# A change to a kernel

A Trainium2 kernel in raw Bass for eight cores. Each change is traced through the code before it is run; then its result is given, and at the end why.

## The inputs

The reference program's inputs, by name, type and shape, before any split over the cores:

~~~text
x: float32 [8, 64, 256, 4]
x_txt: int32 [8, 77]
L0_tok_Wq_w: float32 [64, 64]
L0_tok_Wq_b: float32 [64]
L0_tok_Wk_w: float32 [64, 64]
L0_tok_Wk_b: float32 [64]
L0_tok_Wv_w: float32 [64, 64]
L0_tok_Wv_b: float32 [64]
L0_tok_w_bias: float32 [256, 256]
L0_tok_out_w: float32 [256, 256]
L0_tok_out_b: float32 [256]
L0_tok_ln_g: float32 [256]
L0_tok_ln_b: float32 [256]
L0_tok_local_mask: bool [256, 256]
L0_txt_emb_table: float32 [50257, 64]
L0_txt_conv_w: float32 [3, 64, 64]
L0_txt_conv_b: float32 [64]
L0_txt_spos0: float32 [64, 64]
L0_txt_spos1: float32 [64, 64]
L0_attn_q_proj_weight: float32 [256, 256]
L0_attn_k_proj_weight: float32 [256, 256]
L0_attn_v_proj_weight: float32 [256, 256]
L0_attn_o_proj_weight: float32 [256, 256]
L0_ffn_w_gate: int32 [768, 256]
L0_ffn_w_up: int32 [768, 256]
L0_ffn_w_down: int32 [256, 768]
~~~

## The kernel

This version passes the check below. Parts that the changes do not touch are left out, as marked.

~~~python
from contextlib import ExitStack
import numpy as np
import concourse.bass as bass
from concourse import mybir
CORES = 8
F, L, H4 = 64, 256, 4
MODEL = H4 * F
T = 77
S = L + T
HEADS, HD = 16, 16
HIDDEN = 768
P = 128
CH = MODEL // P
HC = HIDDEN // P
TILES = [(0, P), (P, P), (2 * P, T)]
QT = S // 3
QTE = QT + QT % 2
QW = [S, S - P, T]
QOFF = [0, S, 2 * S - P]
PW = sum(QW)
SB = -(-S // 32)
EPS = 1e-5
MASKED = -1e30
HSCALE = 0.5
WARM, WARM_NORM, WARM_FFN = (3, 3, 2), (6, 2), 7
HPAIRS = HEADS // 2
STK = 64
GROUPS = HEADS // 4
BIG = 256.0
BY_TENSOR = (0, 1)
FIRST = {1: [("W", 0, 0), ("W", 0, 1), ("W", 1, 0), ("W", 1, 1)], 6: [("F", 2, 0)], 7: [("V", 1, 0)]}
BETWEEN = {3: [("W", 2, 0)], 5: [("V", 0, 1), ("V", 0, 2)], 7: [("V", 1, 1), ("V", 1, 2)]}
AFTER = {3: [("W", 2, 1)], 4: [("V", 0, 0)]}
def _step(i):
    units = [("T", i - 2, 0)] if i >= 2 else []
    units += [("M", i, 1)] + FIRST.get(i, []) + [("X", i - 1, 0)]
    if i >= 2:
        units += [("T", i - 2, 1)]
    units += BETWEEN.get(i, [])
    if i + 1 < HPAIRS:
        units += [("M", i + 1, 0)]
    return units + AFTER.get(i, [])
UNITS = [("P", 1, 0), ("Q", 0, 0), ("K", 0, 0), ("Q", 1, 0), ("K", 1, 0), ("M", 0, 0), ("M", 0, 1), ("M", 1, 0),
         ("P", 1, 1), ("P", 1, 2)]
# ... lines 45 to 48 left out
def place(unit):
    kind, pr, f = unit
    if kind == "P":
        return (0, 3)[pr]
    if kind == "M":
        return 1 if f else (0, 2)[pr % 2]
    return (2, 0)[(pr + f + (pr == HPAIRS - 1)) % 2]
def read_out(unit):
    kind, pr, f = unit
    return {"P": ("low_ready", 2 * pr + 2), "M": ("row_max", 2 * pr + f + 1),
            "T": ("exp_done", 3 * pr + 2 * f + 1)}[kind]
FFN_ORDER = (2, 0, 1)
def build(nc, x_mix, x_flat, tokens, pos, wkvq, wbt, maskt, outw, rows3,
          emb, convw, spos, wqkv_t, wo_t, select, fourth, shift_rows, wgu, wd, out):
    f32, bf16, f16 = mybir.dt.float32, mybir.dt.bfloat16, mybir.dt.float16
    i32, u8 = mybir.dt.int32, mybir.dt.uint8
    ALU, ACT, AX = mybir.AluOpType, mybir.ActivationFunctionType, mybir.AxisListType
    ctx = ExitStack()
    with ctx:
        def sb(name, shape, dt=f32):
            return ctx.enter_context(nc.sbuf_tensor(name, shape, dt))
# ... lines 70 to 77 left out
        tok_sb = sb("tok_sb", [T, 1], i32)
        pos_sb = sb("pos_sb", [T, F])
        emb_sb = sb("emb_sb", [T, F])
        conv_sb = sb("conv_sb", [F + 1, 3, F])
        spos_sb = sb("spos_sb", [P, F])
        xcT = sb("xcT", [F + 1, T + 2])
# ... lines 84 to 87 left out
        selT = sb("selT", [P, T])
        xs = sb("xs", [P, 2, 2, P])
        xf = sb("xf", [P, 2, MODEL])
        xfb = sb("xfb", [P, 2, MODEL])
        wkvq_sb = sb("wkvq_sb", [P, 5 * F + 1])
        pick = sb("pick", [P, P], bf16)
        bias_parts = sb("bias_parts", [P, 2 * F], bf16)
# ... lines 95 to 97 left out
        mask_sb = sb("mask_sb", [P, 2, L], u8)
        wbm = sb("wbm", [P, 2, L])
        ew = sb("ew", [P, 2, L])
        outw_sb = sb("outw_sb", [P, CH, MODEL])
        rows_sb = sb("rows_sb", [P, 3, MODEL])
# ... lines 103 to 111 left out
        st_f, mv_f, ve_f, rs_f = sb("st_f", [P, 3, 6]), sb("mv_f", [P, 3, 2]), sb("ve_f", [P, 3]), sb("rs_f", [P, 3])
        wqkv_sb = sb("wqkv_sb", [P, 3, CH, MODEL])
        wo_sb = sb("wo_sb", [P, 2, MODEL])
        sel_sb = sb("sel_sb", [P, 4, 4, P], f16)
        shift_sb = sb("shift_sb", [P, 1])
        xln = sb("xln", [P, 3, MODEL])
        xlnT = sb("xlnT", [P, CH, S])
        q_hi, q_lo, k_hi, k_lo = (sb(n, [P, CH, S], f16) for n in ("q_hi", "q_lo", "k_hi", "k_lo"))
        QS = sb("QS", [P, HPAIRS, S + S % 2], f16)
        KS = sb("KS", [P, HPAIRS, S + S % 2], f16)
        V = sb("V", [P, 3, HEADS, 2 * HD])
# ... lines 123 to 137 left out
        hTl = sb("hTl", [P, HC, S], f16)
        ost = sb("ost", [P, 3, MODEL])
        wgu_sb = sb("wgu_sb", [P, 2, CH, HIDDEN], f16)
        wd_sb = sb("wd_sb", [P, HC, MODEL], f16)
        turned_rows = nc.dram_tensor("stack_rows", (2, 2, P, 4, S), f16).ap()
        ones = nc.const_aps.tensor(1.0, [P, 512], bf16)
        PAIRS = [ctx.enter_context(nc.psum_tensor(f"banks{i}", [P, 1024], f32)) for i in range(4)]
        bank = [PAIRS[i // 2][:, 512 * (i % 2):512 * (i % 2) + 512] for i in range(8)]
        VALUES = (bank[0][:, 0:MODEL], bank[1][:, 0:MODEL], bank[7][:, 0:MODEL])
        RES = (bank[2][:, 0:MODEL], bank[5][:, 0:MODEL], bank[6][:, 0:MODEL])
        def stack_bank(u):
            return (bank[2:4], bank[4:6])[u[1]]["QK".index(u[0])]
        WV = (bank[7], bank[7], bank[3], bank[4])
        MAXIMA = bank[6][:, 0:3 * QTE // 2].bitcast(f16)
        XFT = (bank[7], bank[4], bank[3])
        DEN = ((bank[5], bank[6]), (bank[0], bank[1]))
        NUM = (bank[7], bank[2])
        ROWS = (slice(0, F), slice(F, P))
        def by_head(a):
            return a.rearrange("p (q r d) -> p r q d", q=2, r=2)
        def keys_values(t, kv):
            return PAIRS[t].rearrange("p (r z q w d) -> p r z q w d", r=2, z=2, q=2, w=2)[:, :, 0, :, kv, :]
        LAST = (slice(0, P), slice(P, S))
        STACK_ROWS = (slice(P // 2, P), slice(0, P))
        MIX_AT, ATT_AT = (0, 2), (1, 3, 4)
        STEPS = ((0, 1), (1, 3), (3, 5))
        LAST_BLOCKS = ((2 * P // 32, SB), (0, 2 * P // 32))
        GATE_UP = (bank[0:2], bank[4:6])
        DOWN = (bank[2], bank[3], bank[6])
        XT = bank[3:6]
        names = """loaded_tok loaded_x loaded_x_rest loaded_wkvq loaded_wb loaded_mask xfb_ready loaded_text loaded_xf loaded_rows
        loaded_outw loaded_qkv loaded_sel loaded_shift loaded_wo loaded_ffw consts_ready mask_consts zeros_ready gathered
        dve_consts picked bias_split half_bias mix_consts ew_ready
        kv_mm q_mm ek_ready ekv_ready tq_ready sg_ready den_mm num_mm den_inverse gate_by_den y_ready mixout_mm
        mix_bn mix_aggr mix_gain eps_ready rstd_ready resid_ready text_step text_shifted text_tr text_mm text_act
        att_bn att_aggr att_applied
        xt_tr xt_copied xt_copied_last qk_mm high_ready low_ready stack_mm first_queries stacked
        v_mm v_ready row_max_mm row_max maxima_ready
        mt_tr shifted st_mm exp_done selected pv_mm sums_turned sums_inverted weighed joined oproj_mm resid_kept
        ffn_bn ffn_aggr ffn_eps ffn_rstd ffn_applied fxt_tr
        fx_hi fx_lo gate_mm up_mm tanh_done a_ready h_ready h_hi h_lo h_last h_hi_last h_lo_last
        down_mm final_ready out_stored""".split()
        names += ["fourth_rows", "rows_out_0", "rows_out_1", "stacks_2", "stacks_4", "stacks_6"]
        s = {n: ctx.enter_context(nc.semaphore(n)) for n in names}
        block = ctx.enter_context(nc.Block())
        @block.sync
        def _(sp):
            def load(dst, src, name):
                sp.dma_start(dst, src).then_inc(s[name], 16)
            load(xs[:, 0, :, :], x_mix[:, 0, :, :], "loaded_x")
            load(xs[:, 1, :, :], x_mix[:, 1, :, :], "loaded_x_rest")
            load(mask_sb[:, :, :], maskt, "loaded_mask")
            load(pos_sb[:, :], pos, "loaded_text")
            load(conv_sb[:, :, :], convw, "loaded_text")
            load(rows_sb[:, :, :], rows3, "loaded_rows")
            load(xf[:, :, :], x_flat, "loaded_xf")
            load(outw_sb[:, :, :], outw, "loaded_outw")
            load(spos_sb[:, :], spos, "loaded_text")
            load(shift_sb[:, :], shift_rows, "loaded_shift")
            for c in range(2):
                rows = STACK_ROWS[c]
                for qk in range(2):
                    load(turned_rows[c, qk, rows, 3, :], fourth[qk, rows, :], "fourth_rows")
            sp.wait_ge(s["gathered"], 16)
            load(wqkv_sb[:, :, :, :], wqkv_t, "loaded_qkv")
            load(sel_sb[:, :, :, :], select, "loaded_sel")
            load(wo_sb[:, :, :], wo_t, "loaded_wo")
            def rows_out(c):
                rows = STACK_ROWS[c]
                count = rows.stop - rows.start
                for halved, parts in (("high_ready", ((q_hi, slice(0, 2), 2), (k_hi, slice(0, 4, 2), 2))),
                                      ("low_ready", ((q_lo, slice(2, 3), 1), (k_lo, slice(1, 2), 1)))):
                    for qk, (src, slots, n) in enumerate(parts):
                        sp.wait_ge(s[halved], 2 * c + qk + 1)
                        sp.dma_start(turned_rows[c, qk, rows, slots, :],
                                     src[rows, c, :].unsqueeze(1).to_broadcast([count, n, S])) \
                            .then_inc(s[f"rows_out_{c}"], 16)
            def stacks_in(c, pr):
                sp.wait_ge(s["fourth_rows"], 64)
                sp.wait_ge(s[f"rows_out_{c}"], 64)
                row = 2 * HD * (pr % 4)
                for qk, stack in enumerate((QS, KS)):
                    sp.dma_start(stack[:, pr:pr + 2, 0:S],
                                 turned_rows[c, qk, row:row + 4 * HD, :, :].rearrange("(r i) s w -> (i s) r w", r=2)) \
                        .then_inc(s[f"stacks_{pr}"], 16)
            rows_out(0)
            stacks_in(0, 2)
            rows_out(1)
            stacks_in(1, 4)
            stacks_in(1, 6)
            sp.wait_ge(s["final_ready"], 2)
            sp.dma_start(out[0:2 * P, :].rearrange("(t p) m -> p t m", t=2), ost[:, 0:2, :]) \
                .then_inc(s["out_stored"], 16)
            sp.wait_ge(s["final_ready"], 3)
            sp.dma_start(out[2 * P:S, :], ost[0:T, 2, :]).then_inc(s["out_stored"], 16)
            sp.wait_ge(s["out_stored"], 32)
        @block.gpsimd
        def _(pool):
            g = nc.gpsimd
            g.memset(ident[:, :], 0.0).then_inc(s["consts_ready"], 1)
            g.memset(ident_h[:, :], 0.0).then_inc(s["consts_ready"], 1)
            pool.wait_ge(s["consts_ready"], 2)
            for m in (ident, ident_h):
                g.affine_select(out=m[:, :], in_=m[:, :], compare_op=ALU.not_equal, fill=1.0, base=0,
                                pattern=[[-1, P]], channel_multiplier=1).then_inc(s["consts_ready"], 1)
            g.memset(nhalf[:, :], -0.5)
            g.memset(half[:, :], 0.5).then_inc(s["consts_ready"], 1)
            g.memset(eye[:, :, :], 0.0).then_inc(s["mask_consts"], 1)
            g.memset(causal[:, :, :], 0.0).then_inc(s["mask_consts"], 1)
            pool.wait_ge(s["mask_consts"], 2)
            for r in ROWS:
                g.affine_select(out=eye[r, :, :], in_=eye[r, :, :], compare_op=ALU.not_equal, fill=1.0, base=0,
                                pattern=[[F, 2], [-1, QT]], channel_multiplier=1).then_inc(s["mask_consts"], 1)
                g.affine_select(out=causal[r, :, :], in_=causal[r, :, :], compare_op=ALU.is_ge, fill=MASKED, base=0,
                                pattern=[[F, 2], [-1, QT]], channel_multiplier=1).then_inc(s["mask_consts"], 1)
            pool.wait_ge(s["mask_consts"], 6)
            pool.wait_ge(s["loaded_tok"], 16)
            g.indirect_dma_start(emb_sb[:, :], None, emb, bass.IndirectOffsetOnAxis(tok_sb[:, 0:1], 0)) \
                .then_inc(s["gathered"], 16)
            g.memset(V[:, :, :, :], 0.0).then_inc(s["zeros_ready"], 1)
            pool.wait_ge(s["zeros_ready"], 1)
# ... lines 259 to 261 left out
            def biased_input(t):
                pool.wait_ge(s["loaded_xf"], 16)
                pool.wait_ge(s["loaded_rows"], 16)
                g.tensor_tensor(xfb[:, t, :], xf[:, t, :], rows_sb[:, 0, :], ALU.add).then_inc(s["xfb_ready"], 1)
            def gate(t, c):
                pool.wait_ge(s["den_inverse"], CH * t + c + 1)
                r = slice(P * t, P * t + P)
                g.tensor_tensor(gd[:, c, r], rden[:, c, r], sg[:, c, r], ALU.mult).then_inc(s["gate_by_den"], 1)
            def inverse_roots(n):
                pool.wait_ge(s["eps_ready"], n + 1)
                a, b = STEPS[n]
                g.tensor_tensor(rs_x[:, a:b], ve_x[:, a:b], nhalf[:, 0:b - a], ALU.pow).then_inc(s["rstd_ready"], 1)
            def ffn_inverse_root(t, count):
                rows = TILES[t][1]
                pool.wait_ge(s["ffn_eps"], count)
                g.tensor_tensor(rs_f[0:rows, t:t + 1], ve_f[0:rows, t:t + 1], nhalf[0:rows, 0:1], ALU.pow) \
                    .then_inc(s["ffn_rstd"], 1)
# ... lines 279 to 285 left out
            inverse_roots(0)
            pool.wait_ge(s["text_step"], 2)
            g.tensor_tensor(selx[:, :, :], resid[0:T, 2, :].rearrange("p (k w f) -> p k w f", k=2, w=2)[:, :, 0, :],
                            smx[:, :].unsqueeze(2).to_broadcast([T, 2, F]), ALU.subtract).then_inc(s["text_shifted"], 1)
            pool.dma_start(wgu_sb[:, :, :, :], wgu).then_inc(s["loaded_ffw"], 16)
            inverse_roots(1)
            pool.dma_start(wd_sb[:, :, :], wd).then_inc(s["loaded_ffw"], 16)
            inverse_roots(2)
            def split_max(pr):
                pool.wait_ge(s["row_max"], 2 * pr + 2)
                if pr >= 2:
                    pool.wait_ge(s["mt_tr"], pr - 1)
                m = mx[0:QT, pr, :, :]
                hi, lo = (mhl[0:QT, pr % 2, :, :].rearrange("p t (e w) -> p t e w", e=2)[:, :, :, 3 + 4 * n]
                          for n in range(2))
                g.tensor_scalar(hi, m, -1.0 / BIG, None, ALU.mult).then_inc(s["maxima_ready"], 1)
                pool.wait_ge(s["maxima_ready"], 3 * pr + 1)
                g.tensor_scalar(mbig[0:QT, :, :], hi, BIG, None, ALU.mult).then_inc(s["maxima_ready"], 1)
                pool.wait_ge(s["maxima_ready"], 3 * pr + 2)
                g.tensor_tensor(lo, m, mbig[0:QT, :, :], ALU.add).then_inc(s["maxima_ready"], 1)
            for u in UNITS:
                kind, pr, f = u
                if kind == "M" and f == 1:
                    split_max(pr)
                if kind != "T":
                    continue
                for kt in ((0,), (1, 2))[f]:
                    rows = TILES[kt][1]
                    pool.wait_ge(s["exp_done"], 3 * pr + kt + 1)
                    blk = probs[0:rows, pr, :, QOFF[kt]:QOFF[kt] + rows]
                    g.affine_select(out=blk, in_=blk, compare_op=ALU.is_ge, fill=0.0, base=0,
                                    pattern=[[0, 2], [1, rows]], channel_multiplier=-1).then_inc(s["selected"], 1)
            for n, t in enumerate(FFN_ORDER):
                ffn_inverse_root(t, n + 1)
            for c in range(HC - 1):
                pool.wait_ge(s["h_hi"], c + 1)
                g.tensor_tensor(hTl[:, c, :], hh[:, c % 2, :], hTh[:, c, :], ALU.subtract).then_inc(s["h_lo"], 1)
        @block.scalar
        def _(act):
            a = nc.scalar
            act.dma_start(tok_sb[:, :], tokens).then_inc(s["loaded_tok"], 16)
            act.dma_start(wkvq_sb[:, :], wkvq).then_inc(s["loaded_wkvq"], 16)
            act.dma_start(wb_sb[:, :, :], wbt).then_inc(s["loaded_wb"], 16)
            a.activation(wake[0:1, :], ones[0:1, 0:1], ACT.Exp).then_inc(s["ew_ready"], 1)
            act.wait_ge(s["loaded_wkvq"], 16)
            a.copy(bias_parts[:, :], wkvq_sb[:, 3 * F:5 * F]).then_inc(s["bias_split"], 1)
            a.activation(half_bq[:, :], wkvq_sb[:, 5 * F:5 * F + 1], ACT.Copy, scale=0.5).then_inc(s["half_bias"], 1)
            for t in range(2):
                act.wait_ge(s["kv_mm"], t + 1)
                a.activation(by_head(ekv[:, t, 1, :]), keys_values(t, 0), ACT.Exp) \
                    .then_inc(s["ek_ready"], 1)
            act.wait_ge(s["mix_consts"], 1)
            a.activation(ew[:, :, :], wbm[:, :, :], ACT.Exp).then_inc(s["ew_ready"], 1)
            act.wait_ge(s["q_mm"], 1)
            act.wait_ge(s["half_bias"], 1)
            a.activation(tq[:, :, :], bank[4].rearrange("p (c l) -> p c l", c=CH), ACT.Tanh,
                         bias=half_bq[:, 0:1], scale=0.5) \
                .then_inc(s["tq_ready"], 1)
            act.wait_ge(s["consts_ready"], 5)
            act.wait_ge(s["tq_ready"], 1)
            a.activation(sg[:, :, :], tq[:, :, :], ACT.Identity, bias=half[:, 0:1], scale=0.5) \
                .then_inc(s["sg_ready"], 1)
            act.wait_ge(s["loaded_shift"], 16)
            act.wait_ge(s["text_tr"], 1)
            act.wait_ge(s["dve_consts"], 2)
            a.copy(xcT[0:F, 2:T + 2], bank[5][0:F, 0:T]).then_inc(s["text_act"], 1)
            text = resid[0:T, 2, :].rearrange("p (k w f) -> p k w f", k=2, w=2)
            act.wait_ge(s["text_mm"], 1)
            a.copy(text[:, 1, 0, :], bank[6][0:T, 0:F]).then_inc(s["text_act"], 1)
            act.wait_ge(s["text_shifted"], 1)
            a.activation(selx[:, :, :], selx[:, :, :], ACT.Exp).then_inc(s["text_act"], 1)
            act.wait_ge(s["text_tr"], 2)
            a.copy(selT[:, :], bank[5][:, P:P + T]).then_inc(s["text_act"], 1)
            act.wait_ge(s["text_step"], 4)
            act.wait_ge(s["text_mm"], 2)
            for k, src in enumerate((bank[6][0:T, F:2 * F], bank[5][0:T, L:L + F])):
                a.activation(text[:, k, 1, :], src, ACT.Copy, scale=srec[:, k:k + 1]).then_inc(s["text_act"], 1)
            for n in range(2):
                t0, rows = TILES[n]
                act.wait_ge(s["xt_tr"], n + 1)
                a.copy(xlnT[:, :, t0:t0 + rows], XT[n][:, 0:CH * P].rearrange("p (c w) -> p c w", c=CH)[:, :, 0:rows]) \
                    .then_inc(s["xt_copied"], 1)
            def high_halves(pr):
                for qk, dst in enumerate((q_hi, k_hi)):
                    act.wait_ge(s["qk_mm"], 2 * pr + qk + 1)
                    a.copy(dst[:, pr, :], PAIRS[(0, 3)[pr]][:, 512 * qk:512 * qk + S]).then_inc(s["high_ready"], 1)
            def query_stack(pr, src):
                act.wait_ge(s["stack_mm"], 2 * BY_TENSOR.index(pr) + 1)
                a.copy(QS[:, pr, 0:S], src[:, 0:S]).then_inc(s["stacked"], 1)
            def key_stack(pr, src):
                act.wait_ge(s["stack_mm"], 2 * BY_TENSOR.index(pr) + 2)
                a.activation(KS[:, pr, 0:S], src[:, 0:S], ACT.Identity, bias=shift_sb[:, 0:1]).then_inc(s["stacked"], 1)
            def value_copies(t):
                act.wait_ge(s["v_mm"], t + 1)
                rows = TILES[t][1]
                for b in range(2):
                    last = a.copy(V[0:rows, t, :, :].rearrange("p (c b j) w -> p c b j w", b=2, j=4)
                                  [:, :, b, :, HD * b:HD * b + HD],
                                  VALUES[t][0:rows, :].rearrange("p (c b j d) -> p c b j d", b=2, j=4, d=HD)[:, :, b])
                last.then_inc(s["v_ready"], 1)
            high_halves(0)
            act.wait_ge(s["zeros_ready"], 3)
            for u in UNITS:
                kind, pr, f = u
                if kind == "Q" and pr:
# ... lines 391 to 397 left out
                elif kind == "T":
                    pair = PAIRS[place(u)]
                    act.wait_ge(s["st_mm"], 2 * pr + f + 1)
                    for kt in ((0,), (1, 2))[f]:
                        rows, off = TILES[kt][1], (0, 0, QW[1])[kt]
                        a.activation(probs[0:rows, pr, :, QOFF[kt]:QOFF[kt] + QW[kt]],
                                     pair[0:rows, :].rearrange("p (e w) -> p e w", e=2)[:, :, off:off + QW[kt]],
                                     ACT.Exp, scale=HD ** -0.5).then_inc(s["exp_done"], 1)
            for n, t in enumerate(FFN_ORDER):
                t0, rows = TILES[t]
# ... lines 408 to 427 left out
        def _(dve):
# ... lines 429 to 436 left out
            v.memset(mhl[:, :, :, :], 0.0).then_inc(s["dve_consts"], 1)
            bias = wkvq_sb[:, 3 * F:5 * F]
            dve.wait_ge(s["loaded_wkvq"], 16)
            dve.wait_ge(s["bias_split"], 1)
# ... lines 441 to 446 left out
            v.tensor_tensor(bias_parts[F + 32:P, :], bias_rest[F + 32:P, :], bias_parts[F + 32:P, :], ALU.subtract) \
                .then_inc(s["bias_split"], 1)
            dve.wait_ge(s["loaded_wb"], 16)
            dve.wait_ge(s["loaded_mask"], 16)
            v.tensor_tensor(wbm[:, :, :], wb_sb[:, :, :], mask_sb[:, :, :], ALU.mult).then_inc(s["mix_consts"], 1)
            for t in range(2):
                dve.wait_ge(s["ek_ready"], t + 1)
                v.tensor_tensor(by_head(ekv[:, t, 0, :]), by_head(ekv[:, t, 1, :]), keys_values(t, 1), ALU.mult).then_inc(s["ekv_ready"], 1)
            xe_x1 = resid[0:T, 2, :].rearrange("p (k w f) -> p k w f", k=2, w=2)
            def average(t, c):
                r = slice(P * t, P * t + P)
                dve.wait_ge(s["num_mm"], t + 1)
                dve.wait_ge(s["gate_by_den"], CH * t + c + 1)
                v.tensor_tensor(yT[:, c, r], gd[:, c, r], NUM[t][:, P * c:P * c + P], ALU.mult).then_inc(s["y_ready"], 1)
            def invert(t, c):
                dve.wait_ge(s["den_mm"], CH * t + c + 1)
                v.reciprocal(rden[:, c, P * t:P * t + P], DEN[t][c][:, 0:P]) \
                    .then_inc(s["den_inverse"], 1)
            class Norm:
                def __init__(self, name, st, mv, ve, rs):
                    self.name, self.st, self.mv, self.ve, self.rs = name, st, mv, ve, rs
                def sums(self, t, src):
                    rows = TILES[t][1]
                    v.bn_stats(self.st[0:rows, t, :], src).then_inc(s[self.name + "_bn"], 1)
                def moments(self, t, count):
                    rows = TILES[t][1]
                    dve.wait_ge(s[self.name + "_bn"], count)
                    v.bn_aggr(self.mv[0:rows, t, :], self.st[0:rows, t, :]).then_inc(s[self.name + "_aggr"], 1)
                def add_eps(self, t, tiles):
                    rows = TILES[t][1]
                    dve.wait_ge(s[self.name + "_aggr"], tiles)
                    v.tensor_scalar(self.ve[0:rows, t:t + 1], self.mv[0:rows, t, 1:2], EPS, None, ALU.add) \
                        .then_inc(s[self.name + "_eps"], 1)
                def apply(self, t, count, src, dst):
                    rows = TILES[t][1]
                    dve.wait_ge(s[self.name + "_rstd"], count)
                    v.tensor_scalar(dst[0:rows, t, :], src, self.mv[0:rows, t, 0:1], self.rs[0:rows, t:t + 1],
                                    ALU.subtract, ALU.mult).then_inc(s[self.name + "_applied"], 1)
            def mix_sums(t):
                dve.wait_ge(s["mixout_mm"], t + 1)
                v.bn_stats(st_m[:, t, :], bank[3 + t][:, 0:MODEL]).then_inc(s["mix_bn"], 1)
            def mix_moments(t):
                dve.wait_ge(s["mix_bn"], t + 1)
                v.bn_aggr(mv_x[:, MIX_AT[t], :], st_m[:, t, :]).then_inc(s["mix_aggr"], 1)
            def gain(t):
                dve.wait_ge(s["mix_aggr"], t + 1)
                v.scalar_tensor_tensor(out=hg[:, t, :], in0=bank[3 + t][:, 0:MODEL], scalar=mv_x[:, MIX_AT[t], 0:1],
                                       in1=rows_sb[:, 1, :], op0=ALU.subtract, op1=ALU.mult).then_inc(s["mix_gain"], 1)
            def shift(t):
                dve.wait_ge(s["rstd_ready"], t + 1)
                dve.wait_ge(s["mix_gain"], t + 1)
                v.scalar_tensor_tensor(out=resid[:, t, :], in0=hg[:, t, :], scalar=rs_x[:, MIX_AT[t]:MIX_AT[t] + 1],
                                       in1=rows_sb[:, 2, :], op0=ALU.mult, op1=ALU.add).then_inc(s["resid_ready"], 1)
            def att_sums(t):
                rows = TILES[t][1]
                if t < 2:
                    dve.wait_ge(s["resid_ready"], t + 1)
                else:
                    dve.wait_ge(s["text_act"], 6)
                v.bn_stats(st_a[0:rows, t, :], resid[0:rows, t, :]).then_inc(s["att_bn"], 1)
            def att_moments(t):
                rows = TILES[t][1]
                dve.wait_ge(s["att_bn"], t + 1)
                v.bn_aggr(mv_x[0:rows, ATT_AT[t], :], st_a[0:rows, t, :]).then_inc(s["att_aggr"], 1)
            def add_eps(n, mix_count, att_count):
                dve.wait_ge(s["mix_aggr"], mix_count)
                if att_count:
                    dve.wait_ge(s["att_aggr"], att_count)
                a, b = STEPS[n]
                v.tensor_scalar(ve_x[:, a:b], mv_x[:, a:b, 1], EPS, None, ALU.add).then_inc(s["eps_ready"], 1)
            def att_apply(t):
                rows, at = TILES[t][1], ATT_AT[t]
                dve.wait_ge(s["rstd_ready"], 3 if t else 2)
                v.tensor_scalar(xln[0:rows, t, :], resid[0:rows, t, :], mv_x[0:rows, at, 0:1], rs_x[0:rows, at:at + 1],
                                ALU.subtract, ALU.mult).then_inc(s["att_applied"], 1)
            invert(0, 0)
            invert(0, 1)
            average(0, 0)
            dve.wait_ge(s["loaded_text"], 48)
            dve.wait_ge(s["gathered"], 16)
            v.scalar_tensor_tensor(out=xe_x1[:, 0, 0, :], in0=emb_sb[:, :], scalar=float(F) ** 0.5, in1=pos_sb[:, :],
                                   op0=ALU.mult, op1=ALU.add).then_inc(s["text_step"], 1)
            average(0, 1)
# ... lines 530 to 565 left out
            def low_halves(c):
                pair = PAIRS[(0, 3)[c]]
                for qk, (hi, lo) in enumerate(((q_hi, q_lo), (k_hi, k_lo))):
                    dve.wait_ge(s["high_ready"], 2 * c + qk + 1)
                    v.tensor_tensor(lo[:, c, :], pair[:, 512 * qk:512 * qk + S], hi[:, c, :], ALU.subtract) \
                        .then_inc(s["low_ready"], 1)
            def row_max(u, pair):
                _, pr, f = u
                dve.wait_ge(s["row_max_mm"], 2 * pr + f + 1)
                both = pair[0:QT, :].rearrange("p (e w) -> p e w", e=2)
                for t, off in (((0, 0), (1, QT)), ((2, 0),))[f]:
                    last = v.tensor_reduce(mx[0:QT, pr, t, :], both[:, :, off:off + QT * (t + 1)], axis=AX.X,
                                           op=ALU.max)
                last.then_inc(s["row_max"], 1)
            def shift_queries(pr):
                dve.wait_ge(s["mt_tr"], pr + 1)
                q3 = QS[:, pr, 0:S].rearrange("p (t w) -> p t w", t=3)
                v.tensor_tensor(q3, q3, MAXIMA.rearrange("p (t w) -> p t w", t=3)[:, :, 0:QT], ALU.add) \
                    .then_inc(s["shifted"], 1)
            def turn(g):
                dve.wait_ge(s["pv_mm"], g + 1)
                if g >= 2:
                    dve.wait_ge(s["weighed"], g - 1)
                v.transpose(turned[:, g % 2, :, :], WV[g][:, 0:32 * SB].rearrange("p (b c) -> p b c", c=32)) \
                    .then_inc(s["sums_turned"], 1)
            def invert_sums(g):
                dve.wait_ge(s["sums_turned"], g + 1)
                v.reciprocal(inverse[:, g % 2, :], turned[:, g % 2, :, HD * (1 - g % 2)]) \
                    .then_inc(s["sums_inverted"], 1)
            def weigh(g):
                dve.wait_ge(s["sums_inverted"], g + 1)
                b = HD * (g % 2)
                v.tensor_tensor(weighed[:, g // 2, :, b:b + HD], turned[:, g % 2, :, b:b + HD],
                                inverse[:, g % 2, :].unsqueeze(2).to_broadcast([P, SB, HD]), ALU.mult) \
                    .then_inc(s["weighed"], 1)
            def turn_back(c, blocks):
                dve.wait_ge(s["weighed"], 2 * c + 2)
                b0, b1 = blocks
                v.transpose(oh[:, c, 32 * b0:32 * b1].rearrange("p (b c) -> p b c", c=32),
                            weighed[:, c, b0:b1, :]).then_inc(s["joined"], 1)
# ... lines 606 to 635 left out
            def attended(t):
                return RES[t][0:TILES[t][1], :]
            def ffn_sums(t, parts):
                dve.wait_ge(s["oproj_mm"], parts)
                ffn.sums(t, attended(t))
            def low_half(n):
                t0, rows = TILES[FFN_ORDER[n]]
                dve.wait_ge(s["fx_hi"], n + 1)
                v.tensor_tensor(xfl[:, :, t0:t0 + rows],
                                XFT[n][:, 0:CH * P].rearrange("p (c w) -> p c w", c=CH)[:, :, 0:rows],
                                xfh[:, :, t0:t0 + rows], ALU.subtract).then_inc(s["fx_lo"], 1)
            ffn_sums(2, 1)
            ffn.moments(2, 1)
            ffn_sums(0, 2)
            ffn.add_eps(2, 1)
            ffn.moments(0, 2)
            ffn_sums(1, 3)
            ffn.add_eps(0, 2)
            ffn.moments(1, 3)
            ffn.add_eps(1, 3)
            ffn.apply(2, 1, attended(2), xlnf)
            ffn.apply(0, 2, attended(0), xlnf)
            ffn.apply(1, 3, attended(1), xlnf)
            low_half(0)
            low_half(1)
            low_half(2)
            for c in range(HC):
                gate, up = GATE_UP[c % 2]
                dve.wait_ge(s["tanh_done"], c + 1)
                v.scalar_tensor_tensor(out=ag[:, c % 2, :], in0=tg[:, c % 2, :], scalar=1.0, in1=gate[:, 0:S],
                                       op0=ALU.add, op1=ALU.mult).then_inc(s["a_ready"], 1)
                dve.wait_ge(s["a_ready"], c + 1)
                dve.wait_ge(s["up_mm"], c + 1)
                if c >= 2:
                    dve.wait_ge(s["h_lo"], c - 1)
                for n, r in enumerate((slice(0, S),) if c < HC - 1 else LAST):
                    v.scalar_tensor_tensor(out=hh[:, c % 2, r], in0=ag[:, c % 2, r], scalar=HSCALE / (2 * 127.0 ** 2),
                                           in1=up[:, r], op0=ALU.mult, op1=ALU.mult) \
                        .then_inc(s["h_ready" if c < HC - 1 else "h_last"], 1)
            for n, r in enumerate(LAST):
                dve.wait_ge(s["h_hi_last"], n + 1)
                v.tensor_tensor(hTl[:, HC - 1, r], hh[:, (HC - 1) % 2, r], hTh[:, HC - 1, r], ALU.subtract) \
                    .then_inc(s["h_lo_last"], 1)
            for t, (_, rows) in enumerate(TILES):
                dve.wait_ge(s["down_mm"], t + 1)
                v.scalar_tensor_tensor(out=ost[0:rows, t, :], in0=DOWN[t][0:rows, 0:MODEL],
                                       scalar=1.0 / (127.0 * HSCALE), in1=resid[0:rows, t, :],
                                       op0=ALU.mult, op1=ALU.add).then_inc(s["final_ready"], 1)
        @block.tensor
        def _(pe):
            mm, tr = nc.tensor.matmul, nc.tensor.transpose
            def keep_warm(dst, n):
                for _ in range(n):
                    mm(dst, ones[:, 0:P], ones, start=True, stop=True)
            for b, n in zip((7, 6, 3), WARM):
                keep_warm(bank[b], n)
            pe.wait_ge(s["picked"], 3)
            pe.wait_ge(s["loaded_wkvq"], 16)
            for t, name in enumerate(("loaded_x", "loaded_x_rest")):
                pe.wait_ge(s[name], 16)
                for hp in range(2):
                    for r, half_bank in zip(ROWS, bank[2 * t:2 * t + 2]):
                        mm(half_bank[:, P * hp:P * hp + P], xs[r, t, hp, :], wkvq_sb[r, 0:2 * F],
                           start=(hp == 0), stop=False, skip_group_check=True)
            pe.wait_ge(s["bias_split"], 4)
            for t in range(2):
                for half_bank in bank[2 * t:2 * t + 2]:
                    last = mm(half_bank[:, 0:2 * P], pick[:, :],
                              bias_parts[:, :].unsqueeze(1).to_broadcast([P, 2, P]),
                              start=False, stop=True, skip_group_check=True)
                last.then_inc(s["kv_mm"], 1)
            for hp in range(2):
                for r in ROWS:
                    last = mm(bank[4][r, L * hp:L * hp + L].rearrange("p (t l) -> p t l", t=2),
                              wkvq_sb[r, 2 * F:3 * F], xs[r, :, hp, :], start=True, stop=True)
            last.then_inc(s["q_mm"], 1)
            def average(dst, nd, t, c):
                for kt in range(2):
                    last = mm(dst, ekv[:, kt, nd, P * c:P * c + P], ew[:, kt, P * t:P * t + P],
                              start=(kt == 0), stop=(kt == 1))
                return last
            def denominators(t):
                for c in range(CH):
                    average(DEN[t][c][:, 0:P], 1, t, c).then_inc(s["den_mm"], 1)
            def numerators(t):
                for c in range(CH):
                    last = average(NUM[t][:, P * c:P * c + P], 0, t, c)
                last.then_inc(s["num_mm"], 1)
            pe.wait_ge(s["ew_ready"], 2)
            pe.wait_ge(s["ek_ready"], 2)
            denominators(0)
            pe.wait_ge(s["ekv_ready"], 2)
            numerators(0)
            denominators(1)
            numerators(1)
            pe.wait_ge(s["consts_ready"], 4)
            pe.wait_ge(s["text_step"], 1)
            tr(bank[5][0:F, 0:T], resid[0:T, 2, 0:F], ident[0:T, 0:T]).then_inc(s["text_tr"], 1)
            def mixer_out(t):
                pe.wait_ge(s["xfb_ready"], t + 1)
                mm(bank[3 + t][:, 0:MODEL], ident[:, :], xfb[:, t, :], start=True, stop=False)
                for c in range(CH):
                    pe.wait_ge(s["y_ready"], CH * t + c + 1)
                    last = mm(bank[3 + t][:, 0:MODEL], yT[:, c, P * t:P * t + P], outw_sb[:, c, :],
                              start=False, stop=(c == CH - 1))
                last.then_inc(s["mixout_mm"], 1)
            pe.wait_ge(s["loaded_outw"], 16)
            mixer_out(0)
            pe.wait_ge(s["text_act"], 1)
            for tap in range(3):
                last = mm(bank[6][0:T, 0:F], xcT[:, tap:tap + T], conv_sb[:, tap, :], start=(tap == 0), stop=(tap == 2))
            last.then_inc(s["text_mm"], 1)
            pe.wait_ge(s["tq_ready"], 1)
            mixer_out(1)
            pe.wait_ge(s["text_act"], 3)
            tr(bank[5][:, P:P + T], selx[:, :, :].rearrange("p k f -> p (k f)"), ident[0:T, 0:T]) \
                .then_inc(s["text_tr"], 1)
            pe.wait_ge(s["text_act"], 4)
            for k, dst in enumerate((bank[6][0:T, F:2 * F], bank[5][0:T, L:L + F])):
                last = mm(dst, selT[F * k:F * k + F, :], spos_sb[F * k:F * k + F, :], start=True, stop=True)
            last.then_inc(s["text_mm"], 1)
            keep_warm(bank[7], WARM_NORM[0])
            def project(dst, qk, c, t0, cols):
                for kc in range(CH):
                    last = mm(dst[:, t0:t0 + cols], wqkv_sb[:, qk, kc, P * c:P * c + P], xlnT[:, kc, t0:t0 + cols],
                              start=(kc == 0), stop=(kc == CH - 1))
                return last
            def values(t, kc):
                t0, rows = TILES[t]
                dst = VALUES[t]
                last = mm(dst[0:rows, :], xlnT[:, kc, t0:t0 + rows], wqkv_sb[:, 2, kc, :], start=(kc == 0),
                          stop=(kc == CH - 1), skip_group_check=True)
                if kc == CH - 1:
                    last.then_inc(s["v_mm"], 1)
            pe.wait_ge(s["loaded_qkv"], 16)
            def columns(n):
                pe.wait_ge(s["att_applied"], n + 1)
                rows = TILES[n][1]
                for c in range(CH):
                    last = tr(XT[n][:, P * c:P * c + rows], xln[0:rows, n, P * c:P * c + P], ident[0:rows, 0:rows])
                last.then_inc(s["xt_tr"], 1)
            def first_projections(n, qk):
                if n < 2:
                    pe.wait_ge(s["xt_copied"], n + 1)
                else:
                    pe.wait_ge(s["xt_copied_last"], 1)
                last = project(PAIRS[0][:, 512 * qk:512 * qk + S], qk, 0, *TILES[n])
                if n == 2:
                    last.then_inc(s["qk_mm"], 1)
            def projections(c, t, qk):
                last = project(PAIRS[3][:, 512 * qk:512 * qk + S], qk, c, *TILES[t])
                if t == 2:
                    last.then_inc(s["qk_mm"], 1)
# ... lines 789 to 795 left out
            for n in range(1, 3):
                for qk in range(2):
                    first_projections(n, qk)
            def stack(pr, qk, dst):
                hi, lo = ((q_hi, q_lo), (k_hi, k_lo))[qk]
                c = pr // 4
                pe.wait_ge(s["high_ready"], 2 * c + qk + 1)
                mm(dst[:, 0:S], sel_sb[:, pr % 4, 2 * qk, :], hi[:, c, :], start=True, stop=False)
                pe.wait_ge(s["low_ready"], 2 * c + qk + 1)
                mm(dst[:, 0:S], sel_sb[:, pr % 4, 2 * qk + 1, :], lo[:, c, :], start=False, stop=True) \
                    .then_inc(s["stack_mm"], 1)
            def scores_by_query(u, pair):
# ... lines 808 to 814 left out
                for n, (t, off) in enumerate((((0, 0), (1, QT)), ((2, 0),))[f]):
                    for e in range(2):
                        dst, r = pair[0:QT, 512 * e:512 * e + 512], slice(STK * e, STK * e + STK)
                        mm(dst[:, off:off + QT * (t + 1)], QS[r, pr, QT * t:QT * t + QT], KS[r, pr, 0:QT * (t + 1)],
                           start=(n == 0), stop=False, skip_group_check=True)
                for h in range(2):
                    for e in range(2):
                        dst, r = pair[0:QT, 512 * e:512 * e + S], slice(STK * e, STK * e + STK)
                        if f == 0:
                            at = dst.rearrange("p (b w) -> p b w", b=3)[:, 0:3:2, :]
                            mask = causal[r, h, :].unsqueeze(1).to_broadcast([STK, 2, QT])
                        else:
                            at, mask = dst[:, 2 * QT:S], causal[r, h, :]
                        last = mm(at, eye[r, h, :], mask, start=False, stop=(h == 1), skip_group_check=True)
                last.then_inc(s["row_max_mm"], 1)
            def maxima_to_rows(u):
                pr = u[1]
                pe.wait_ge(s["maxima_ready"], 3 * pr + 3)
                if pr:
                    pe.wait_ge(s["shifted"], pr)
                else:
                    pe.wait_ge(s["low_ready"], 4)
                for t in range(3):
                    last = tr(MAXIMA[:, QTE * t:QTE * t + QT], mhl[0:QT, pr % 2, t, :],
                              ident_h[0:QT, 0:QT])
                last.then_inc(s["mt_tr"], 1)
            def scores_by_key(u, pair):
                _, pr, f = u
                pe.wait_ge(s["shifted"], pr + 1)
                for n, kt in enumerate(((0,), (1, 2))[f]):
                    t0, rows = TILES[kt]
                    for e in range(2):
                        r = slice(STK * e, STK * e + STK)
                        off = 512 * e + (0, 0, QW[1])[kt]
                        last = mm(pair[0:rows, off:off + QW[kt]], KS[r, pr, t0:t0 + rows], QS[r, pr, t0:S],
                                  start=(n == 0), stop=True, skip_group_check=True)
                last.then_inc(s["st_mm"], 1)
            def weighted_values(u):
                _, g, kt = u
                t0, rows = TILES[kt]
                pe.wait_ge(s["selected"], 3 * (2 * g + 1) + kt + 1)
                for j in range(4):
                    last = mm(WV[g][32 * j:32 * j + 32, t0:S], V[0:rows, kt, 4 * g + j, :],
                              probs[0:rows, 2 * g + j // 2, j % 2, QOFF[kt]:QOFF[kt] + QW[kt]],
                              start=(kt == 0), stop=(kt == len(TILES) - 1), skip_group_check=True)
                if kt == len(TILES) - 1:
                    last.then_inc(s["pv_mm"], 1)
            def residual_tokens(f):
                for t in ((0, 1), (2,))[f]:
                    rows = TILES[t][1]
                    mm(RES[t][0:rows, :], ident[0:rows, 0:rows], resid[0:rows, t, :], start=True, stop=False,
                       skip_group_check=True)
            def out_projection(g, f):
                pe.wait_ge(s["joined"], 3 - f if g else 1)
                for t in ((0, 1), (2,))[f]:
                    t0, rows = TILES[t]
                    last = mm(RES[t][0:rows, :], oh[:, g // 2, t0:t0 + rows], wo_sb[:, g // 2, :], start=False,
                              stop=(g == 2), skip_group_check=True)
                    if g == 2:
                        last.then_inc(s["oproj_mm"], 1)
            pe.wait_ge(s["loaded_sel"], 16)
            pe.wait_ge(s["loaded_wo"], 16)
            pe.wait_ge(s["mask_consts"], 6)
            holder = {0: ("P", 0, 2)}
            for u in UNITS:
# ... lines 880 to 886 left out
                if kind == "P":
                    for qk in range(2):
                        if (f, qk) != (0, 0):
                            projections(pr, f, qk)
                elif kind in "QK":
                    stack(pr, "QK".index(kind), stack_bank(u))
# ... lines 893 to 926 left out
            def ffn_columns(n):
                t = FFN_ORDER[n]
                rows = TILES[t][1]
                pe.wait_ge(s["ffn_applied"], n + 1)
                for c in range(CH):
                    last = tr(XFT[n][:, P * c:P * c + rows], xlnf[0:rows, t, P * c:P * c + P], ident[0:rows, 0:rows])
                last.then_inc(s["fxt_tr"], 1)
            def first_chunk(n, x, halved):
                t0, rows = TILES[FFN_ORDER[n]]
                pe.wait_ge(s[halved], n + 1)
                for gu, done in enumerate(("gate_mm", "up_mm")):
                    for kc in range(CH):
                        last = mm(GATE_UP[0][gu][:, t0:t0 + rows], wgu_sb[:, gu, kc, 0:P], x[:, kc, t0:t0 + rows],
                                  start=(kc == 0 and x is xfh), stop=(kc == CH - 1 and x is xfl), skip_group_check=True)
                    if n == 2 and x is xfl:
                        last.then_inc(s[done], 1)
# ... lines 943 to 952 left out
            def ffn_product(dst, gu, c, name):
                for kc in range(CH):
                    for x in (xfh, xfl):
                        last = mm(dst[:, 0:S], wgu_sb[:, gu, kc, P * c:P * c + P], x[:, kc, :],
                                  start=(kc == 0 and x is xfh), stop=(kc == CH - 1 and x is xfl))
                last.then_inc(s[name], 1)
            for c in range(1, HC + 3):
# ... lines 960 to 968 left out
                if c >= 3:
                    k = c - 3
                    def down(x, t):
                        t0, rows = TILES[t]
                        return mm(DOWN[t][0:rows, 0:MODEL], x[:, k, t0:t0 + rows], wd_sb[:, k, :],
                                  start=(k == 0 and x is hTh), stop=(k == HC - 1 and x is hTl), skip_group_check=True)
                    if k < HC - 1:
                        for x, done in ((hTh, "h_hi"), (hTl, "h_lo")):
# ... lines 977 to 986 left out
def kernel(**inputs):
# ... lines 988 to 991 left out
    def halves(w):
        return w.T.reshape(-1, P, w.shape[0]).transpose(1, 0, 2)
    select = np.zeros((4, 2, HD, 4, 4, 2, HD, 4), np.float16)
    pairs, dims = np.arange(4)[:, None], np.arange(HD)[None, :]
    for which, slots in enumerate(((0, 1), (2,), (0, 2), (1,))):
        for slot in slots:
            for e in range(2):
                select[pairs, e, dims, pairs, which, e, dims, slot] = 1.0
    shift_rows = np.zeros((2, HD, 4, 1), np.float32)
    shift_rows[:, 0, 3] = BIG
    shift_rows[:, 1, 3] = -1.0
    fourth = np.zeros((2, 4, 2, HD, S), np.float16)
    fourth[1, :, :, 0, :] = BIG
    fourth[1, :, :, 1, :] = -1.0
    depth = F // 2
    angle = np.arange(T, dtype=np.float32)[:, None] * \
        (np.float32(1.0) / np.float32(2500) ** (np.arange(depth, dtype=np.float32)[None, :] / np.float32(depth)))
    pos = np.concatenate([np.sin(angle), np.cos(angle)], -1).astype(np.float32)
    conv = np.concatenate([x["L0_txt_conv_w"].transpose(1, 0, 2), np.zeros((1, 3, F), np.float32)], 0)
    conv[F, 2, :] = x["L0_txt_conv_b"]
    wo = x["L0_attn_o_proj_weight"].T.reshape(2, 2, 4, HD, MODEL).transpose(2, 1, 3, 0, 4)
    kv_bias = np.concatenate([x["L0_tok_Wk_b"], x["L0_tok_Wv_b"]])
    wkvq = np.concatenate([np.tile(np.concatenate([x[f"L0_tok_W{n}_w"].T for n in "kvq"], 1), (2, 1)),
                           np.broadcast_to(kv_bias[None], (P, 2 * F)), np.tile(x["L0_tok_Wq_b"], 2)[:, None]], 1)
    shared = dict(
        pos=pos, wkvq=wkvq,
        wbt=halves(x["L0_tok_w_bias"]), maskt=halves(x["L0_tok_local_mask"]),
        outw=x["L0_tok_out_w"].reshape(CH, P, MODEL).transpose(1, 0, 2),
        rows3=np.broadcast_to(np.stack([x["L0_tok_out_b"], x["L0_tok_ln_g"], x["L0_tok_ln_b"]])[None],
                              (P, 3, MODEL)),
        emb=x["L0_txt_emb_table"], convw=conv,
        spos=np.concatenate([x["L0_txt_spos0"], x["L0_txt_spos1"]], 0),
        wqkv_t=np.stack([halves(x[f"L0_attn_{n}_proj_weight"]) for n in "qkv"], 1),
        wo_t=wo.reshape(P, 2, MODEL),
        select=select.reshape(P, 4, 4, P), shift_rows=shift_rows.reshape(P, 1),
        fourth=fourth.reshape(2, P, S),
        wgu=np.stack([halves(x["L0_ffn_w_gate"]), halves(x["L0_ffn_w_up"])], 1),
        wd=halves(x["L0_ffn_w_down"]),
# ... lines 1030 to 1042 left out
    for name, a in sent[0].items():
        dt = mb.dt.uint8 if a.dtype == bool else mb.dt.from_np(a.dtype)
        args[name[3:]] = nc.dram_tensor(name, a.shape, dt, kind="ExternalInput").ap()
    args["out"] = nc.dram_tensor("out", (S, MODEL), mb.dt.float32, kind="ExternalOutput").ap()
    build(nc, **args)
    r = run_bass_kernel_spmd(nc, sent, core_ids=list(range(CORES)))
    return np.stack([r.results[core]["out"] for core in range(CORES)])
~~~

## The check

Each version is built for the chip and then run in the instruction-level simulator with its race detector on. The run must end, and the outputs must be finite and agree with the reference within bounds. A version can fail by a data race, a semaphore race, a deadlock, NaN or inf, wrong values, a read of memory that it has not written, or a refusal by the build. The simulator fills memory that was never written with NaN and refuses most reads of bytes that still belong to an earlier tile.

## Change 1, to the kernel above

~~~diff
--- before.py
+++ after.py
@@ -187,17 +187,14 @@
             load(xs[:, 0, :, :], x_mix[:, 0, :, :], "loaded_x")
             load(xs[:, 1, :, :], x_mix[:, 1, :, :], "loaded_x_rest")
             load(mask_sb[:, :, :], maskt, "loaded_mask")
-            load(pos_sb[:, :], pos, "loaded_text")
-            load(conv_sb[:, :, :], convw, "loaded_text")
+            load(shift_sb[:, :], shift_rows, "loaded_shift")
+            sp.wait_ge(s["loaded_wb"], 16)
             load(rows_sb[:, :, :], rows3, "loaded_rows")
             load(xf[:, :, :], x_flat, "loaded_xf")
             load(outw_sb[:, :, :], outw, "loaded_outw")
+            load(pos_sb[:, :], pos, "loaded_text")
+            load(conv_sb[:, :, :], convw, "loaded_text")
             load(spos_sb[:, :], spos, "loaded_text")
-            load(shift_sb[:, :], shift_rows, "loaded_shift")
-            for c in range(2):
-                rows = STACK_ROWS[c]
-                for qk in range(2):
-                    load(turned_rows[c, qk, rows, 3, :], fourth[qk, rows, :], "fourth_rows")
             sp.wait_ge(s["gathered"], 16)
             load(wqkv_sb[:, :, :, :], wqkv_t, "loaded_qkv")
             load(sel_sb[:, :, :, :], select, "loaded_sel")
@@ -335,7 +332,9 @@
                 a.activation(by_head(ekv[:, t, 1, :]), keys_values(t, 0), ACT.Exp) \
                     .then_inc(s["ek_ready"], 1)
             act.wait_ge(s["mix_consts"], 1)
-            a.activation(ew[:, :, :], wbm[:, :, :], ACT.Exp).then_inc(s["ew_ready"], 1)
+            for t in range(2):
+                r = slice(P * t, P * t + P)
+                a.activation(ew[:, :, r], wbm[:, :, r], ACT.Exp).then_inc(s["ew_ready"], 1)
             act.wait_ge(s["q_mm"], 1)
             act.wait_ge(s["half_bias"], 1)
             a.activation(tq[:, :, :], bank[4].rearrange("p (c l) -> p c l", c=CH), ACT.Tanh,
@@ -697,6 +696,12 @@
                     for r, half_bank in zip(ROWS, bank[2 * t:2 * t + 2]):
                         mm(half_bank[:, P * hp:P * hp + P], xs[r, t, hp, :], wkvq_sb[r, 0:2 * F],
                            start=(hp == 0), stop=False, skip_group_check=True)
+            def queries(hp):
+                for r in ROWS:
+                    last = mm(bank[4][r, L * hp:L * hp + L].rearrange("p (t l) -> p t l", t=2),
+                              wkvq_sb[r, 2 * F:3 * F], xs[r, :, hp, :], start=True, stop=True)
+                return last
+            queries(0)
             pe.wait_ge(s["bias_split"], 4)
             for t in range(2):
                 for half_bank in bank[2 * t:2 * t + 2]:
@@ -704,11 +709,7 @@
                               bias_parts[:, :].unsqueeze(1).to_broadcast([P, 2, P]),
                               start=False, stop=True, skip_group_check=True)
                 last.then_inc(s["kv_mm"], 1)
-            for hp in range(2):
-                for r in ROWS:
-                    last = mm(bank[4][r, L * hp:L * hp + L].rearrange("p (t l) -> p t l", t=2),
-                              wkvq_sb[r, 2 * F:3 * F], xs[r, :, hp, :], start=True, stop=True)
-            last.then_inc(s["q_mm"], 1)
+            queries(1).then_inc(s["q_mm"], 1)
             def average(dst, nd, t, c):
                 for kt in range(2):
                     last = mm(dst, ekv[:, kt, nd, P * c:P * c + P], ew[:, kt, P * t:P * t + P],
@@ -726,6 +727,7 @@
             denominators(0)
             pe.wait_ge(s["ekv_ready"], 2)
             numerators(0)
+            pe.wait_ge(s["ew_ready"], 3)
             denominators(1)
             numerators(1)
             pe.wait_ge(s["consts_ready"], 4)
~~~

### Trace

1. The diff, hunk by hunk, with no judgement.
   - Sync queue: `pos_sb` and `conv_sb` loads (`loaded_text`) move behind `outw_sb`. The `shift_sb` load (`loaded_shift`) moves ahead of `rows_sb`. `sp.wait_ge(s["loaded_wb"], 16)` is new. The nested loop that loads `fourth` into `turned_rows[c, qk, rows, 3, :]` with `fourth_rows` is removed.
   - Scalar engine: one Exp over `ew` becomes two, columns 0:128 and 128:256, each adding 1 to `ew_ready`.
   - Tensor engine: `queries(hp)` is defined. `queries(0)` runs before the `bias_split` wait, `queries(1)` after the bias matmuls with `q_mm`. Bank 4, `xs` and `wkvq_sb` are touched.
   - Tensor engine: `pe.wait_ge(s["ew_ready"], 3)` is added before `denominators(1)`.

2. The new wait `sp.wait_ge(s["loaded_wb"], 16)`: can it block for ever? The increment is `act.dma_start(wb_sb[:, :, :], wbt).then_inc(s["loaded_wb"], 16)`, the third instruction of the scalar block. Nothing printed precedes it there except two other DMA starts, neither held by a wait. One DMA gives exactly 16, so the wait is met. The loads of `xs` and `mask_sb` are already issued on sync by then, so nothing that ACT needs is held behind the wait.

3. The moved text loads. DVE waits `dve.wait_ge(s["loaded_text"], 48)`, three DMAs of 16. All three loads are still present: `pos_sb`, `conv_sb`, `spos_sb`, so the total is 48. The wait takes the full total, so no partial count from several DMAs in flight can meet it; the Trainium skill's DMA page warns of intermediate values, and 48 is reached only when all have landed. `conv_sb` is read by the PE after `text_act` 1, which follows `text_tr` 1, which follows `text_step` 1, whose DVE instruction is behind that wait. The order carries over.
   `shift_sb` still gets one load and `act.wait_ge(s["loaded_shift"], 16)` is one DMA's full count. Moving it earlier overwrites nothing, since `shift_sb` has no other printed writer.

4. The removed loop. What did it count? `for c in range(2)`, `for qk in range(2)`: four DMAs, 16 each, so `fourth_rows` reached 64. Which waits go with it? `stacks_in` has `sp.wait_ge(s["fourth_rows"], 64)`. That function is unchanged and is still called: `stacks_in(0, 2)`, `stacks_in(1, 4)`, `stacks_in(1, 6)`.
   Has the loop been re-added elsewhere? The added lines of the four hunks contain no `fourth_rows` and no `fourth[`. The hunk headers confirm it: after the first hunk (17 lines to 14) the offset is -3, the second starts at 335 against 332, the third at 697 against 696 after a net +2, the fourth at 704 against 709 after a net +6, the fifth at 726 against 727 after a net -4. No unshown insertion fits between them.
   Could an unseen line of the kernel raise `fourth_rows`? The left-out lines are unchanged, and in the passing kernel the four printed DMAs alone make up the waited 64. An extra increment in the unseen lines could let that wait pass before all four loads landed. The printed lines show no other increment.

5. Running the sync queue by hand. `rows_out(0)` waits for `high_ready` 1, 2 and `low_ready` 1, 2, which ACT and DVE supply without the stacks, so its four DMAs are issued and `rows_out_0` goes to 64. Then `stacks_in(0, 2)` reaches `fourth_rows` >= 64 with the semaphore at 0. The sync engine stops there. `rows_out(1)`, `stacks_in(1, 4)`, `stacks_in(1, 6)` and the two output DMAs stand behind it on the same queue and are never issued. `out_stored` stays 0.
   The stacks for pairs 2 to 7 in `QS` and `KS` are filled from these DMAs (`stacks_2`, `stacks_4`, `stacks_6`); the consumers' waits lie in left-out lines of `scores_by_query`, so they are not judged. The sync block alone never ends, whatever they do.
   Slot 3 of `turned_rows` is also never written now, but the DMA that would read it is behind the wait and does not start.

6. The split Exp. Is `ew_ready` still consistent? The wake instruction gives 1, the first half 2, the second 3. All are ACT instructions, and the Trainium skill's PSUM page calls ScalarE's queue strict FIFO, so count 2 means the first half is complete with the wake before it. `denominators(0)` and `numerators(0)` read `ew[:, kt, 0:128]`, written for both `kt` by the first half, because `ew[:, :, r]` spans the middle dimension. For t = 1 the columns are 128:256, covered by the wait for 3. The source `wbm` is complete at `mix_consts` 1. Operands are SBUF to SBUF with matching shapes [128, 2, 128]. This part holds.

7. The split queries. `queries(0)` comes after the loop over t, so `loaded_x`, `loaded_x_rest` and `loaded_wkvq` have each been waited for at 16. It writes bank 4, columns 0:256, partitions 0:64 and 64:128. The warm matmuls use banks 7, 6 and 3, so bank 4 has no printed earlier user. Does `start=True` of `queries(1)` harm the first half? The Trainium skill's PSUM page says `first_mm` clears bits and not data; the first half is finished and nothing adds to it, so its values stay.
   The open accumulations lie in banks 0 to 3, separate zero regions, so the pending bias matmuls still add. `q_mm` is on the last matmul of `queries(1)`; matmuls complete in program order, so Tanh over the whole of bank 4 sees both halves.

8. The wait for 3 before `denominators(1)`: can it form a cycle? The second Exp on ACT needs only `mix_consts`, which DVE raises after `wb_sb` and `mask_sb` land. The PE is not involved. `denominators(1)` writes banks 0 and 1, whose readers are covered by the waits `ek_ready` 2 and `ekv_ready` 2 just above.

9. Weighing. Steps 2, 3, 6, 7 and 8 found no conflict in the reordering. Step 4 with step 5 leaves a wait with no printed increment, and it is met on every schedule: sync stands at `fourth_rows` >= 64 with the count at 0. The unwritten slot 3 ranks below, since its reader never issues. The forecast is a hang on the sync engine at the first `stacks_in`, with the output never stored.

Verdict before the run: it deadlocks (chance of passing: 2 in 100).

### Result

The version deadlocked.

~~~text
DeadlockException: Deadlock detected!
simulate(): machine quiescent with 46 timeline(s) still parked — deadlock:
  core 0 I-175: parked on SemWait { wait: SyncWait { sync_type: semaphore, id: 169, ant_name: Some("exp_done"), wait_mode: sem_ge_imm, wait_value: Some(1), wait_reg: None }, receive_overhead_ns: 35 }
  core 0 I-342: parked on SemWait { wait: SyncWait { sync_type: semaphore, id: 168, ant_name: Some("st_mm"), wait_mode: sem_ge_imm, wait_value: Some(1), wait_reg: None }, receive_overhead_ns: 8 }
[cut]
~~~

## Trying a fix

Steps 4 and 5 found it: `stacks_in(0, 2)` waits for 64 on `fourth_rows`, which nothing printed raises. The cut message shows waiters for `exp_done` 1 (I-175) and `st_mm` 1 (I-342); likely downstream, behind the missing `stacks_2`. A repair must restore the four loads.

~~~diff
--- before.py
+++ after.py
@@ -200,4 +200,8 @@
             load(sel_sb[:, :, :, :], select, "loaded_sel")
             load(wo_sb[:, :, :], wo_t, "loaded_wo")
+            for c in range(2):
+                rows = STACK_ROWS[c]
+                for qk in range(2):
+                    load(turned_rows[c, qk, rows, 3, :], fourth[qk, rows, :], "fourth_rows")
             def rows_out(c):
                 rows = STACK_ROWS[c]
~~~

Four loads of 16 give the 64 that `stacks_in` waits for, and slot 3 is written before any stack reads it. They stand behind the weight loads, so the new load order stays. They depend on no compute beyond `gathered`, and `rows_out` writes only slots 0 to 2, so no overlap arises. The split Exp and queries keep their counts. The remaining risk is a fault in left-out lines that the hang hid, which seems small. Chance of passing: 93 in 100.

The patched version passed the check.

The run confirms that restoring the four loads ends the hang; it was not run on a chip. The patch cures the fault and keeps the new load order. It gives up the early start: the four loads now stand behind `sp.wait_ge(s["gathered"], 16)`, and a place right after the `spos_sb` load, ahead of that wait, should also do (not run). "likely downstream, behind the missing `stacks_2`" guesses at left-out waits, and the pass does not prove that chain.

## Why change 1 failed

The rule that decides the case, from the code, is that a wait for at least a count is met only if the increments that can still happen without passing that wait add up to at least that count. Before the change the loop itself protected `stacks_in`: four DMAs of 16 on the same queue, issued ahead of the wait, gave its full count. A chip would hang too: the Trainium skill's page on debugging hangs lists unsatisfiable semaphore waits as a cause (not run).

The trace in hindsight. The forecast before the first run was right, and by the right cause. Steps 4 and 5 decided it.

Step 2 is false in "nothing that ACT needs is held behind the wait": the `loaded_text` loads are behind it, and ACT's `text_tr` wait needs them through `text_step`. It is harmless, since ACT issues the `wb_sb` load before any wait.

Step 4 is false in "The added lines of the four hunks": the diff has five, and the step itself goes on to count a fifth.

Step 8 is false in "needs only `mix_consts`" and "The PE is not involved": on ACT both halves of the Exp stand behind the waits for `kv_mm` 1 and 2, which the PE raises. It is harmless, since the PE issues those matmuls before it waits for `ew_ready`.

Step 5 placed the waits of the stacks' consumers in left-out lines of `scores_by_query`, which is a guess. Its unwritten slot 3 is written again in the patched version. That version keeps the reordering of steps 2, 3, 6, 7 and 8 and passed as a whole, so the check found no fault there, though no run tested those hunks alone.

To carry over. When a change moves a group of DMA loads, check that every removed load whose data is still read or whose count is still waited for is issued again, and not behind a wait that needs it. Then add up the increments left for each semaphore against the waits that still name it.
